# A change to a kernel

A Trainium2 kernel in raw Bass. Each change is traced through the code before it is run; then its result is given, and at the end why.

## The inputs

From the reference program:

~~~python
kernel_name = 'mk_gnn_preln_d2_gnn_r8_c8a63d'
~~~

The reference program's inputs, by name, type and shape:

~~~text
x: float32 [12500, 128]
src: int32 [400000]
dst: int32 [400000]
edge_type_8: int32 [400000]
edge_weight: float32 [400000]
L0_gnn_W1: float32 [257, 128]
L0_gnn_b1: float32 [128]
L0_gnn_W2: float32 [128, 128]
L0_gnn_b2: float32 [128]
L0_gnn_U1: float32 [256, 128]
L0_gnn_c1: float32 [128]
L0_gnn_U2: float32 [128, 128]
L0_gnn_c2: float32 [128]
L1_gnn_weight: float32 [4, 128, 128]
L1_gnn_w_comp: float32 [8, 4]
L1_gnn_root_weight: float32 [128, 128]
L1_gnn_bias: float32 [128]
~~~

## The kernel

This version passes the check below. Parts that the changes do not touch are left out, as marked.

~~~python
import concourse.bass as bass
from concourse import mybir
from contextlib import ExitStack
P = 128
GT = 4
GE = GT * P
GPI = 8
TPI = GT * GPI
# ... lines 9 to 15 stand in the diff
GPL = 16
LEAD = 4
PPL = GPL // 2
QUAD = 2
BANKS = 4
OCT = 4
BEHIND = 11
def after(eng, sem, n):
    if not (isinstance(n, int) and n <= 0):
        eng.wait_ge(sem, n)
def there(k):
    return not (isinstance(k, int) and k < 0)
def gnn(nc, x, dst, first, last, src_cols, dst_cols, next_cols, type_cols, w, W1, b1, W2, b2, U1, c1, U2, c2,
        basis, comp_t, root, bias, out, n_real):
    fp32, bf16, i32 = mybir.dt.float32, mybir.dt.bfloat16, mybir.dt.int32
    ALU, ACT, AX = mybir.AluOpType, mybir.ActivationFunctionType, mybir.AxisListType
    NP, D = x.shape
    NT = NP // P
    ET = src_cols.shape[1]
    EP = ET * P
    ITERS = ET // TPI
    NGRP = ITERS * GPI
    NPAIR = NGRP // 2
    NB, _, _ = basis.shape
    NR = comp_t.shape[1]
    CH = 7
    NCH = NT // CH
    CW = CH * P
    CA = 4 * P
    MP = 112
    MG = NGRP // MP
    HALF = 2 * GE
    EPS = 1e-5
    LOW = 3.0e38
    FAR = 2.0 ** 20
    assert NT % (2 * CH) == 0 and 7 * MG * GE // 2 <= NP and NGRP % MP == 0 and D == P and ITERS >= 3 and NCH >= 8
    p_tab = nc.dram_tensor("p_tab", (NP, D), fp32).ap()
    q_tab = nc.dram_tensor("q_tab", (NP + W, D), fp32).ap()
    h2_tab = nc.dram_tensor("h2_tab", (NP, D), fp32).ap()
    marks = nc.dram_tensor("marks", (2, EP), bf16).ap()
    relc_tab = nc.dram_tensor("relc_tab", (P, ET), bf16).ap()
    p_rows = p_tab.rearrange("(t p) d -> p t d", p=P)
    q_rows = q_tab[0:NP, :].rearrange("(t p) d -> p t d", p=P)
    h2_rows = h2_tab.rearrange("(t p) d -> p t d", p=P)
    x_rows = x.rearrange("(t p) d -> p t d", p=P)
    out_rows = out.rearrange("(t p) d -> p t d", p=P)
    ctx = ExitStack()
    def sem(name):
        return ctx.enter_context(nc.semaphore(name))
    def tensors(stack, tag=""):
        def sb(name, shape, dt):
            return stack.enter_context(nc.sbuf_tensor(name + tag, shape, dt))
        def ps(name, shape):
            return stack.enter_context(nc.psum_tensor(name + tag, shape, fp32))
        return sb, ps
    def row(v):
        return v.rearrange("(a n) -> a n", a=1)
    def col(v):
        return v.rearrange("(n a) -> n a", a=1)
    def flat(v):
        return v.rearrange("p a d -> p (a d)")
    def pairs(eng, step, lead=1):
        for i in range(lead):
            for u in range(2):
                step(i, u)
        with eng.Fori(lead, NCH // 2 - 1) as i:
            for u in range(2):
                step(i, u)
        for u in range(2):
            step(NCH // 2 - 1, u)
    def sweep(eng, step):
        for s in range(TURN):
            step(0, s)
        with eng.Fori(1, NGRP // TURN - 1) as i:
            for s in range(TURN):
                step(i, s)
        for s in range(TURN):
            step(NGRP // TURN - 1, s)
    def marks_memory(work):
        n = MG * GE
# ... lines 96 to 104 left out
    def marks_sync_store(sp, m, wide=False):
# ... lines 106 to 141 left out
    def marks_vector_places(dve, m, base_b, relc):
# ... lines 143 to 149 left out
        nc.vector.scalar_tensor_tensor(out=g3(relc), in0=g3(dcol), scalar=shift[:, 0:1],
                                       in1=base_b[:, :].unsqueeze(2).to_broadcast([P, NGRP, GT]),
# ... lines 152 to 159 left out
    with ctx:
# ... lines 161 to 163 left out
        idx0 = keep("idx0", [P, ET], i32)
        win = keep("win", [1, NGRP], i32)
# ... lines 166 to 187 left out
        with ExitStack() as ph:
# ... lines 189 to 220 left out
            with nc.Block() as block:
                @block.sync
                def _(sp):
# ... lines 224 to 230 left out
                    for k in range(NCH):
                        if k + FIRST < NCH:
                            load(k + FIRST)
                        if k + FIRST == NCH:
                            sp.dma_start(idx0[:, :], src_cols).then_inc(idx_loaded, 16)
# ... lines 236 to 258 left out
                        nc.scalar.activation(std[:, k % 2, :], mv[:, k % 2, :, 1], ACT.Sqrt, bias=epsc[:, 0:1], scale=1.0).then_inc(std_done, 1)
                    def norm(k):
                        act.wait_ge(scaled, k + 1)
                        if k >= 2:
                            act.wait_ge(h_transposed, k - 1)
                        for t in range(CH):
                            ins = nc.scalar.activation(hn[:, k % 2, t, :], xa[:, k * CH + t, :], ACT.Relu,
                                                       bias=nmr[:, k % 2, t:t + 1], scale=rstd[:, k % 2, t:t + 1])
                        ins.then_inc(normed, 1)
                    def keep(k):
                        act.wait_ge(h_transposed, k + 1)
                        nc.scalar.activation(hT[:, k * CW:(k + 1) * CW], psH[:, k % 2, 0:CW], ACT.Copy).then_inc(h_kept, 1)
                    deviation(0)
                    for k in range(NCH):
                        if k + 1 < NCH:
                            deviation(k + 1)
                        norm(k)
                        if k >= 1:
                            keep(k - 1)
                    keep(NCH - 1)
                @block.tensor
                def _(pe):
                    pe.wait_ge(ident_ready, 1)
                    pe.wait_ge(w1_loaded, 16)
                    def turn(k):
                        pe.wait_ge(normed, k + 1)
                        if k >= 2:
                            pe.wait_ge(h_kept, k - 1)
                        for t in range(CH):
                            ins = nc.tensor.transpose(psH[:, k % 2, t * P:(t + 1) * P], hn[:, k % 2, t, :], ident[:, :])
                        ins.then_inc(h_transposed, 1)
                    def project(k):
                        pe.wait_ge(h_kept, k + 1)
                        if k >= 2:
                            pe.wait_ge(p_copied, k - 1)
                        for t in range(CH):
                            a = k * CW + t * P
                            ins = nc.tensor.matmul(psP[:, k % 2, t * P:(t + 1) * P], hT[:, a:a + P], w1a[:, :], start=True, stop=True)
                        ins.then_inc(p_done, 1)
                    for k in range(NCH):
                        turn(k)
                        if k >= 1:
                            project(k - 1)
                    project(NCH - 1)
                @block.vector
                def _(dve):
                    nc.vector.memset(epsc[:, :], EPS).then_inc(eps_ready, 1)
                    def moments(k):
                        dve.wait_ge(x_loaded[k], 16)
                        for t in range(CH):
                            ins = nc.vector.bn_stats(stat[:, k % 2, t, :], xa[:, k * CH + t, :])
                        ins.then_inc(stats_done, 1)
                        dve.wait_ge(stats_done, k + 1)
                        for t in range(CH):
                            ins = nc.vector.bn_aggr(mv[:, k % 2, t, :], stat[:, k % 2, t, :])
                        ins.then_inc(moments_done, 1)
                    def scale(k):
                        dve.wait_ge(std_done, k + 1)
                        if k >= 2:
                            dve.wait_ge(normed, k - 1)
                        nc.vector.reciprocal(rstd[:, k % 2, :], std[:, k % 2, :]).then_inc(rstd_done, 1)
                        dve.wait_ge(rstd_done, k + 1)
                        dve.wait_ge(moments_done, k + 1)
                        nc.vector.scalar_tensor_tensor(out=nmr[:, k % 2, :], in0=mv[:, k % 2, :, 0], scalar=-1.0, in1=rstd[:, k % 2, :],
                                                       op0=ALU.mult, op1=ALU.mult).then_inc(scaled, 1)
                    def copy(k):
                        dve.wait_ge(p_done, k + 1)
                        if k >= 2:
                            dve.wait_ge(p_stored[k % 2], 16 * (k // 2))
                        nc.vector.tensor_copy(pr[:, k % 2, :], psP[:, k % 2, 0:CW]).then_inc(p_copied, 1)
                    moments(0)
                    moments(1)
                    for k in range(NCH):
                        scale(k)
                        if k >= 2:
                            copy(k - 2)
                        if k + 2 < NCH:
                            moments(k + 2)
                    copy(NCH - 2)
                    copy(NCH - 1)
# ... lines 339 to 345 stand in the diff
        rows_loaded = [sem(f"rows_loaded{n}") for n in range(GPI // 2)]
        onehot_ready = sem("onehot_ready")
        z_done = sem("z_done")
        relu_done = sem("relu_done")
        msg_done = sem("msg_done")
        scanned = sem("scanned")
        back_done = sem("back_done")
        picks_ready = sem("picks_ready")
        picked = sem("picked")
        added = sem("added")
        tail_loaded = sem("tail_loaded")
        place_ready = sem("place_ready")
        w1b_loaded = sem("w1b_loaded")
        pad_zeroed = sem("pad_zeroed")
        pad_stored = sem("pad_stored")
        lasts_loaded = sem("lasts_loaded")
        q_done = sem("q_done")
# ... lines 363 to 369 stand in the diff
            with nc.Block() as block:
                @block.gpsimd
                def _(pool):
                    pool.dma_reset()
                    for s in sems:
                        pool.sem_clear(s)
        def max_edges(tag, again, wide=False):
            WQ = W + wide
            with ExitStack() as ph:
                sb, ps = tensors(ph, tag)
                G = sb("G", [P, GPI, GT, D], fp32)
                Qw = sb("Qw", [WQ + 1, GPI, D], fp32)
                oh = sb("oh", [WQ + 1, GPI, GE], fp32)
                Z = sb("Z", [P, 2, GE], fp32)
                R = sb("R", [P, 2, GE], fp32)
                O = sb("O", [P, 2, GE], fp32)
                E = sb("E", [P, 2, GT, W], fp32)
                pl = sb("pl", [WQ, GPI // 2, HALF], bf16)
                mk = sb("mk", [P, GPI // 2, HALF], bf16)
                idxs = sb("idxs", [P, TURN, GT], i32)
                assert NGRP % TURN == 0
                w2 = sb("w2", [P, D], fp32)
                b1c = sb("b1c", [P, 1], fp32)
                b2b = sb("b2b", [P, D], fp32)
                place = sb("place", [P, 1], fp32)
                if wide:
                    tail = sb("tail", [1, NGRP], i32)
                psZ = ps("psZ", [P, 2, GE])
                psM = ps("psM", [P, 2, GE])
                psB = ps("psB", [P, 2, GE])
                psE = ps("psE", [P, 2, GE])
                opening = not again and not wide
                if opening:
                    w1b = sb("w1b", [P, D], fp32)
                    zrow = sb("zrow", [W, D], fp32)
                    relc = sb("relc", [P, ET], bf16)
                    base_b = sb("base_b", [P, NGRP], i32)
                    ends = sb("ends", [1, NGRP], i32)
                    m = marks_memory(work[:, :])
                    qrow = [flat(Z[:, :, :])[:, 0:CW], flat(O[:, :, :])[:, 0:CW]]
                    psQ = [flat(psM[:, :, :]), flat(psB[:, :, :])]
# ... lines 411 to 416 stand in the diff
                            sp.dma_start(ends[:, :], row(last)).then_inc(lasts_loaded, 16)
                            marks_sync_store(sp, m)
                            marks_sync_cols(sp, m)
                            sp.wait_ge(pad_zeroed, 1)
                            sp.dma_start(q_tab[NP:NP + W, :], zrow[:, :]).then_inc(pad_stored, 16)
                        for s in range(GPI):
                            sp.dma_start(Qw[WQ:WQ + 1, s, :], W1[2 * D:2 * D + 1, :]).then_inc(w1c_loaded, 16)
                        sp.dma_start(w2[:, :], W2).then_inc(consts_loaded, 16)
                        sp.dma_start(b1c[:, :], col(b1)).then_inc(consts_loaded, 16)
                        sp.dma_start(b2b[:, :], b2.partition_broadcast(P)).then_inc(consts_loaded, 16)
                        if wide:
                            sp.dma_start(tail[:, :], row(last)).then_inc(tail_loaded, 16)
                            sp.wait_ge(tail_loaded, 16)
                        if opening:
                            for u in range(2):
                                sp.wait_ge(q_stored[u], 16 * (NCH // 2))
                            sp.wait_ge(pad_stored, 16)
                            sp.wait_ge(marks_stored, 32)
                        def step(i, s):
                            k, r = TURN * i + s, s % GPI
# ... lines 437 to 442 stand in the diff
                                r1 = sp.value_load(tail[0:1, bass.ds(k, 1)], min_val=0, max_val=NP)
                                sp.dma_start(Qw[W:WQ, r, :], q_tab[bass.ds(r1, 1), :]).then_inc(rows_loaded[r // 2], 16)
                            if s % 2 == 0:
                                h = r // 2
                                sp.dma_start(oh[WQ:WQ + 1, r:r + 2, :].rearrange("p a e -> p (a e)"),
                                             row(w)[:, bass.ds(k * GE, HALF)]).then_inc(rows_loaded[h], 16)
                                if there(k - GPI):
                                    sp.wait_ge(scanned, k - GPI + 3)
                                    sp.nop(nofuse=True)
                                sp.dma_start(pl[:, h, :], marks[0, bass.ds(k * GE, HALF)].partition_broadcast(WQ)
                                             ).then_inc(places_loaded[h], 16)
                                sp.dma_start(mk[:, h, :], marks[1, bass.ds(k * GE, HALF)].partition_broadcast(P)
                                             ).then_inc(masks_loaded[h], 16)
                        sweep(sp, step)
                        if opening:
                            marks_sync_end(sp, relc[:, :])
                    @block.gpsimd
                    def _(pool):
                        if opening:
                            pool.memset(zrow[:, :], 0.0).then_inc(pad_zeroed, 1)
# ... lines 463 to 469 stand in the diff
                                pool.nop(nofuse=True)
                            for j in range(GT):
                                pool.indirect_dma_start(G[:, r, j, :], None, p_tab,
                                                        bass.IndirectOffsetOnAxis(ap=idxs[:, s, j:j + 1], axis=0)
                                                        ).then_inc(gathered[r], 16)
                        sweep(pool, step)
                    @block.tensor
                    def _(pe):
                        if opening:
                            pe.wait_ge(w1b_loaded, 16)
                            for k in range(NCH):
                                if k >= 2:
                                    pe.wait_ge(q_copied, k - 1)
                                for t in range(CH):
                                    a = k * CW + t * P
                                    ins = nc.tensor.matmul(psQ[k % 2][:, t * P:(t + 1) * P], hT[:, a:a + P], w1b[:, :],
                                                           start=True, stop=True)
                                ins.then_inc(q_done, 1)
                        pe.wait_ge(consts_loaded, 48)
                        pe.wait_ge(w1c_loaded, 16 * GPI)
                        def z(i, s):
                            k, b, r = TURN * i + s, s % 2, s % GPI
                            n = TURN // GPI * i + s // GPI
                            pe.wait_ge(gathered[r], 16 * GT * (n + 1))
                            for j in range(GT):
                                nc.tensor.matmul(psZ[:, b, j * P:(j + 1) * P], G[:, r, j, :], ident[:, :], is_transpose=True,
                                                 start=j == 0, stop=False)
                            pe.wait_ge(onehot_ready, k + 1)
                            if s % 2 == 0:
                                pe.wait_ge(rows_loaded[r // 2], 16 * (3 + 2 * wide) * (n + 1))
                            nc.tensor.matmul(psZ[:, b, :], Qw[:, r, :], oh[:, r, :], start=False, stop=True).then_inc(z_done, 1)
                        def msg(k, b):
                            pe.wait_ge(relu_done, k + 1)
                            nc.tensor.matmul(psM[:, b, :], w2[:, :], Z[:, b, :], start=True, stop=True).then_inc(msg_done, 1)
                        def back(k, b):
                            pe.wait_ge(scanned, k + 2)
                            for j in range(GT):
                                ins = nc.tensor.transpose(psB[:, b, j * P:(j + 1) * P], R[:, b, j * P:(j + 1) * P], ident[:, :])
                            ins.then_inc(back_done, 1)
                        def pick(k, b):
                            pe.wait_ge(picks_ready, k + 1)
                            for j in range(GT):
                                ins = nc.tensor.matmul(psE[:, b, 0:W], O[:, b, j * P:(j + 1) * P], E[:, b, j, :],
                                                       start=j == 0, stop=j == GT - 1)
                            ins.then_inc(picked, 1)
                        def step(i, s):
                            k = TURN * i + s
                            z(i, s)
                            if there(k - 1):
                                msg(k - 1, (s + 1) % 2)
                            if there(k - 2):
                                back(k - 2, s % 2)
                            if there(k - 3):
                                pick(k - 3, (s + 1) % 2)
                        sweep(pe, step)
                        msg(NGRP - 1, 1)
                        back(NGRP - 2, 0)
                        pick(NGRP - 3, 1)
                        back(NGRP - 1, 1)
                        pick(NGRP - 2, 0)
                        pick(NGRP - 1, 1)
                    @block.scalar
                    def _(act):
                        if opening:
                            for k in range(NCH):
                                act.wait_ge(q_done, k + 1)
                                if k >= 2:
                                    act.wait_ge(q_stored[k % 2], 16 * (k // 2))
                                nc.scalar.activation(qrow[k % 2], psQ[k % 2][:, 0:CW], ACT.Copy).then_inc(q_copied, 1)
                                act.wait_ge(q_copied, k + 1)
                                act.dma_start(q_rows[:, k * CH:(k + 1) * CH, :],
                                              qrow[k % 2].rearrange("p (t d) -> p t d", t=CH)).then_inc(q_stored[k % 2], 16)
                            for u in range(2):
                                act.wait_ge(q_stored[u], 16 * (NCH // 2))
                        act.wait_ge(consts_loaded, 48)
                        def step(i, s):
                            k, b = TURN * i + s, s % 2
                            act.wait_ge(z_done, k + 1)
                            if there(k - 2):
                                act.wait_ge(msg_done, k - 1)
                            nc.scalar.activation(Z[:, b, :], psZ[:, b, :], ACT.Relu, bias=b1c[:, 0:1]).then_inc(relu_done, 1)
                        sweep(act, step)
                    @block.vector
# ... lines 553 to 565 stand in the diff
                                dve.wait_ge(z_done, k - GPI + 1)
                            dve.wait_ge(places_loaded[r // 2], 16 * (TURN // GPI * i + s // GPI + 1))
                            nc.vector.tensor_scalar(oh[0:WQ, r, :], pl[:, r // 2, b * GE:(b + 1) * GE], place[0:WQ, 0:1], None,
                                                    ALU.is_equal).then_inc(onehot_ready, 1)
                        def scan(i, s):
                            k, b, r = TURN * i + s, s % 2, s % GPI
                            dve.wait_ge(masks_loaded[r // 2], 16 * (TURN // GPI * i + s // GPI + 1))
                            dve.wait_ge(msg_done, k + 1)
                            dve.wait_ge(scanned, k + 1)
                            if there(k - 2):
                                dve.wait_ge(back_done, k - 1)
                            nc.vector.tensor_tensor_scan(R[:, b, :], mk[:, r // 2, b * GE:(b + 1) * GE], psM[:, b, :],
                                                         R[:, 1 - b, GE - 1:GE], ALU.add, ALU.max).then_inc(scanned, 1)
                        def picks(k, b):
                            dve.wait_ge(back_done, k + 1)
                            if there(k - 2):
                                dve.wait_ge(picked, k - 1)
                            nc.vector.tensor_tensor(O[:, b, :].rearrange("p (j d) -> p j d", j=GT),
                                                    psB[:, b, :].rearrange("p (j d) -> p j d", j=GT),
                                                    b2b[:, :].unsqueeze(1).to_broadcast([P, GT, D]), ALU.add)
                            nc.vector.tensor_tensor(E[:, b, :, :], lane[:, :].unsqueeze(1).to_broadcast([P, GT, W]),
                                                    relL[:, bass.ds(k * GT, GT)].unsqueeze(2).to_broadcast([P, GT, W]),
                                                    ALU.is_equal).then_inc(picks_ready, 1)
                        def add(k, b):
                            dve.wait_ge(picked, k + 1)
                            after(dve, added, k)
                            dve.nop(nofuse=True)
# ... lines 593 to 600 stand in the diff
                            marks_vector_lasts(dve, m, relc[:, :], relL)
                            dve.wait_ge(marks_stored, 32)
                            dve.wait_ge(lasts_loaded, 16)
                            nc.vector.tensor_tensor(ends[:, :], ends[:, :], win[:, :], ALU.subtract).then_inc(pass_step, 1)
                            dve.wait_ge(pass_step, 1)
                            nc.vector.tensor_reduce(npass[0:1, 0:1], ends[:, :], AX.X, ALU.max).then_inc(pass_step, 1)
                            dve.wait_ge(pass_step, 2)
                            nc.vector.tensor_scalar(npass[0:1, 0:1], npass[0:1, 0:1], LOGW, None, ALU.logical_shift_right).then_inc(pass_step, 1)
                            dve.wait_ge(pass_step, 3)
                            nc.vector.tensor_scalar(npass[0:1, 0:1], npass[0:1, 0:1], 1.0, None, ALU.add).then_inc(pass_step, 1)
                            dve.wait_ge(pass_step, 4)
                        if not again:
                            nc.vector.memset(aggT[:, 0:NP + W], 0.0).then_inc(agg_zeroed, 1)
                        dve.wait_ge(place_ready, 1)
                        for s in range(HOT):
                            onehot(0, s)
                        dve.wait_ge(consts_loaded, 48)
                        if not again:
                            dve.wait_ge(agg_zeroed, 1)
                        def step(i, s):
# ... lines 621 to 628 stand in the diff
                                picks(k - 2, s % 2)
                            if there(k - 3):
                                add(k - 3, (s + 1) % 2)
                        sweep(dve, step)
                        scan(NGRP // TURN - 1, TURN - 1)
                        picks(NGRP - 2, 0)
                        add(NGRP - 3, 1)
                        picks(NGRP - 1, 1)
                        add(NGRP - 2, 0)
                        add(NGRP - 1, 1)
        win_moved = sem("win_moved")
        def move_windows(tag, relL=None, wide=False):
            with ExitStack() as ph:
                sb, _ = tensors(ph, tag)
                if relL is None:
                    spare = hT
                    relL = sb("relLm", [P, ET], bf16)
                else:
                    spare = sb("spare", [P, 7 * MG * GE // 2], fp32)
                relc = sb("relcm", [P, ET], bf16)
                base_b = sb("basem", [P, NGRP], i32)
                m = marks_memory(spare[:, :])
                with nc.Block() as block:
                    @block.sync
                    def _(sp):
                        marks_sync(sp, m, base_b)
                        marks_sync_store(sp, m, wide)
                        marks_sync_cols(sp, m)
                        marks_sync_end(sp, relc[:, :])
                    @block.vector
                    def _(dve):
                        step = 0 if wide else W
                        nc.vector.tensor_scalar(win[0:1, :], win[0:1, :], float(step), float(NP), ALU.add, ALU.min).then_inc(win_moved, 1)
                        nc.vector.tensor_scalar(shift[:, :], shift[:, :], -float(step), None, ALU.add).then_inc(shift_set, 1)
                        marks_vector(dve, m, wide)
                        marks_vector_places(dve, m, base_b, relc[:, :])
                        marks_vector_lasts(dve, m, relc[:, :], relL)
        def enter():
            for eng in (nc.sync, nc.gpsimd, nc.tensor, nc.scalar, nc.vector):
                eng.nop(nofuse=True)
        def passes():
            return nc.values_load(npass[0:1, 0:1], min_val=1, max_val=NP // W + 1)
        max_edges("", False)
        more = passes()
        with nc.If(more > 1):
            enter()
            clear(mark_sems + edge_sems)
            move_windows("_w", relL, True)
            max_edges("_w", False, True)
            with nc.Fori(1, more):
                clear(mark_sems + edge_sems)
                move_windows("_a", relL)
                max_edges("_a", True)
        nc.end_ifs()
        estack.close()
        xkeep, _ = tensors(ctx)
        xa = xkeep("xa", [P, NT, D], fp32)
        with ExitStack() as ph:
            sb, ps = tensors(ph)
            u1 = sb("u1", [P, 2, D], fp32)
            u2 = sb("u2", [P, D], fp32)
            rootw = sb("rootw", [P, D], fp32)
            c1c = sb("c1c", [P, 1], fp32)
            biasc = sb("biasc", [P, 1], fp32)
            c2b = sb("c2b", [P, D], fp32)
            epsd = sb("epsd", [P, 1], fp32)
            y1 = sb("y1", [P, CW], fp32)
            hn2 = sb("hn2", [P, 2, CH, D], fp32)
            hs2 = sb("hs2", [P, CW], fp32)
            hr2 = sb("hr2", [P, 2, CW], fp32)
            sq2 = sb("sq2", [P, CW], fp32)
            xsum2 = sb("xsum2", [P, CH], fp32)
            xvar2 = sb("xvar2", [P, CH], fp32)
            std2 = sb("std2", [P, CH], fp32)
            rs2 = sb("rs2", [P, CH], fp32)
            psA = ps("psA", [P, 1024])
            psY = ps("psY", [P, 1024])
            psX = ps("psX", [P, 1024])
            psR = ps("psR", [P, 1024])
            x_first = sem("x_first")
# ... lines 709 to 731 left out
            with nc.Block() as block:
                @block.sync
                def _(sp):
# ... lines 735 to 738 left out
                    def step(i, u):
                        k = 2 * i + u
                        sp.wait_ge(h2_rowed, k + 1)
                        sp.dma_start(h2_rows[:, bass.ds(k * CH, CH), :],
# ... lines 743 to 747 left out
                def _(pe):
                    pe.wait_ge(wts_loaded, 16 * len(loads))
                    def first_layer(k):
                        after(pe, y1_relu, k)
                        for a, n in ((0, CA), (CA, CW - CA)):
                            nc.tensor.matmul(psY[:, a:a + n], u1[:, 0, :], hT[:, bass.ds(k * CW + a, n)], start=True, stop=False)
                            ins = nc.tensor.matmul(psY[:, a:a + n], u1[:, 1, :], aggT[:, bass.ds(k * CW + a, n)], start=False, stop=True)
# ... lines 755 to 774 left out
                    def step(i, u):
                        k = 2 * i + u
                        first_layer(k)
                        if there(k - 3):
                            root_term(k - 3)
                        second_layer(k)
                        if there(k - 2):
# ... lines 782 to 789 left out
                def _(act):
# ... lines 791 to 810 left out
                    def keep_root(k):
                        act.wait_ge(root_done, k + 1)
                        nc.scalar.activation(aggT[:, bass.ds(k * CW, CW)], psR[:, 0:CW], ACT.Identity,
                                             bias=biasc[:, 0:1]).then_inc(root_kept, 1)
                    def step(i, u):
                        k = 2 * i + u
                        update(k)
                        if there(k - 1):
                            square(k - 1, 1 - u)
                        if there(k - 3):
                            keep_root(k - 3)
                        if there(k - 1):
                            deviation(k - 1)
                        if there(k - 2):
# ... lines 825 to 834 left out
                def _(dve):
# ... lines 836 to 839 left out
                    def update(k, u):
                        xc = xa[:, bass.ds(k * CH, CH), :]
# ... lines 842 to 849 left out
                        if there(k - 2):
# ... lines 851 to 864 left out
                    def step(i, u):
                        k = 2 * i + u
                        update(k, u)
                        if there(k - 1):
                            scale(k - 1, 1 - u)
                        variance(k)
                        if isinstance(k, int) and k == 1:
# ... lines 872 to 888 left out
        def sum_edges(tag):
            with ExitStack() as ph:
                sb, ps = tensors(ph, tag)
                L1I = NGRP // GPL
                GN, SN = GPL * GT * D, 2 * 2 * GT * NB * W
                NOCT = NPAIR // OCT
                assert NGRP % GPL == 0 and L1I >= 3 and GN + SN <= NT * P
# ... lines 896 to 917 left out
                idxs = sb("idxs1", [P, GPL, GT], i32)
                psA = ps("psA1", [P, BANKS, 2 * NB * W])
                psV = ps("psV1", [P, 2, OCT * 2 * W])
                with nc.Block() as block:
                    @block.sync
                    def _(sp):
# ... lines 924 to 926 left out
                        def step(i, q):
                            if q % OCT == 0:
                                c, n = q // OCT, 2 * i + q // OCT
                                if there(n - 2):
                                    sp.wait_ge(hot_ready, OCT * (n - 2) + OCT)
                                    sp.nop(nofuse=True)
                                sp.dma_start(typ[:, c, :], type_cols[:, bass.ds(n * TPI, TPI)]).then_inc(kinds_loaded[c], 16)
                                sp.dma_start(relc[:, c, :], relc_tab[:, bass.ds(n * TPI, TPI)]).then_inc(kinds_loaded[c], 16)
                        rounds(sp, step)
                    @block.gpsimd
                    def _(pool):
                        pool.iota(rel_no[:, :], pattern=[[1, NR]], base=0, channel_multiplier=0,
                                  allow_small_or_imprecise_dtypes=True).then_inc(l1_iota, 1)
                        def step(i, q):
# ... lines 941 to 944 left out
                            if there(p - PPL):
                                pool.wait_ge(pair_done, p - PPL + 1)
                                pool.nop(nofuse=True)
                            for s in range(2 * q, 2 * q + 2):
                                for j in range(GT):
                                    pool.indirect_dma_start(G[:, s, j, :], None, h2_tab,
                                                            bass.IndirectOffsetOnAxis(ap=idxs[:, s, j:j + 1], axis=0)
# ... lines 952 to 954 left out
                    def _(pe):
                        pe.wait_ge(l1_consts, 16 * (NB + 1))
                        def sums(i, q):
                            p, b = PPL * i + q, q % BANKS
                            if there(p - BANKS):
# ... lines 960 to 973 left out
                        def step(i, q):
                            p = PPL * i + q
                            ins = sums(i, q)
                            if q % OCT == OCT - 1 and there(p - 2 * OCT + 1):
# ... lines 978 to 993 left out
                    def _(dve):
                        dve.wait_ge(l1_consts, 16 * (NB + 1))
                        dve.wait_ge(l1_iota, 1)
                        def indices(i, q):
                            p = PPL * i + q
                            if there(p - PPL):
                                for n in range(q, q + QUAD):
                                    dve.wait_ge(l1_gathered[n], 16 * 2 * GT * i)
                            dve.nop(nofuse=True)
                            nc.vector.tensor_copy(idxs[:, 2 * q:2 * (q + QUAD), :].rearrange("p s j -> p (s j)"),
                                                  idx0[:, bass.ds(p * 2 * GT, QUAD * 2 * GT)]).then_inc(l1_idx_ready, 1)
# ... lines 1005 to 1017 left out
                        def select(i, q):
                            p = PPL * i + q
                            c, t = q // PPI, q % PPI * 2 * GT
                            if there(p - 2):
# ... lines 1022 to 1027 left out
                            if there(p - 4):
# ... lines 1029 to 1036 left out
                        def add(k, o, g):
# ... lines 1038 to 1040 left out
                            r0 = dve.value_load(win[0:1, bass.ds(k, 1)], min_val=0, max_val=NP)
                            to = aggT[:, bass.ds(r0, W)]
                            c = g // 8 % 2
                            nc.vector.tensor_tensor(to, psV[:, c, g % 8 * W:(g % 8 + 1) * W], to, ALU.add).then_inc(l1_added, 1)
                        for q in range(0, LEAD, QUAD):
                            indices(0, q)
                        def step(i, q):
                            p = PPL * i + q
                            if q % QUAD == 0 and not (isinstance(p, int) and p + LEAD >= NPAIR):
                                indices(i + (q + LEAD) // PPL, (q + LEAD) % PPL)
# ... lines 1051 to 1053 left out
                            if there(p - BEHIND):
# ... lines 1055 to 1058 left out
                        for k in range(2 * (NPAIR - BEHIND), NGRP):
# ... lines 1060 to 1087 left out
        with ExitStack() as ph:
# ... lines 1089 to 1095 left out
            with nc.Block() as block:
                @block.scalar
                def _(act):
                    def step(i, u):
                        k = 2 * i + u
                        if there(k - 2):
                            act.wait_ge(ra_transposed, k - 1)
                        nc.scalar.activation(ra[:, u, :], aggT[:, bass.ds(k * CW, CW)], ACT.Relu).then_inc(ra_done, 1)
                    pairs(act, step)
                @block.tensor
                def _(pe):
                    def step(i, u):
                        k = 2 * i + u
                        pe.wait_ge(ra_done, k + 1)
                        if there(k - 2):
# ... lines 1111 to 1116 left out
                def _(dve):
                    def step(i, u):
                        k = 2 * i + u
                        dve.wait_ge(ra_transposed, k + 1)
                        xc = xa[:, bass.ds(k * CH, CH), :]
# ... lines 1122 to 1124 left out
                def _(sp):
                    def step(i, u):
                        k = 2 * i + u
                        sp.wait_ge(x2_done, k + 1)
                        sp.dma_start(out_rows[:, bass.ds(k * CH, CH), :], xa[:, bass.ds(k * CH, CH), :]).then_inc(out_stored, 16)
                    pairs(sp, step)
                    sp.wait_ge(out_stored, 16 * NCH)
_INS = ['x', 'dst', 'first', 'last', 'src_cols', 'dst_cols', 'next_cols', 'type_cols', 'w', 'W1', 'b1', 'W2', 'b2', 'U1', 'c1',
        'U2', 'c2', 'basis', 'comp_t', 'root', 'bias']
def kernel(x, src, dst, edge_type_8, edge_weight, L0_gnn_W1, L0_gnn_b1, L0_gnn_W2, L0_gnn_b2, L0_gnn_U1, L0_gnn_c1,
# ... lines 1135 to 1149 left out
    ins = {
        'x': np.pad(x, ((0, n_pad - n), (0, 0))), 'dst': np.pad(dst_pad, (1, 0), constant_values=-1),
        'first': dst_pad[::GE], 'last': dst_pad[GE - 1::GE], 'src_cols': columns(padded(src, 0)), 'dst_cols': columns(dst_pad),
# ... lines 1153 to 1167 left out
~~~

## The check

Each version is built for the chip and then run in the instruction-level simulator with its race detector on. The run must end, and the outputs must be finite and agree with the reference within bounds. A version can fail by a data race, a semaphore race, a deadlock, NaN or inf, wrong values, a read of memory that it has not written, or a refusal by the build. The simulator fills memory that was never written with NaN and refuses most reads of bytes that still belong to an earlier tile.

## Change 1, to the kernel above

~~~diff
--- before.py
+++ after.py
@@ -9,7 +9,6 @@
 PPI = GPI // 2
 TURN = 2 * GPI
 BATCH = 4
-AHEAD = 12
 HOT = 2
 LOGW = 6
 W = 1 << LOGW
@@ -339,7 +338,7 @@
         consts_loaded = sem("consts_loaded")
         w1c_loaded = sem("w1c_loaded")
         agg_zeroed = sem("agg_zeroed")
-        idx_ready = sem("idx_ready")
+        idx_loaded0 = [sem(f"idx_loaded0_{n}") for n in range(TURN // BATCH)]
         gathered = [sem(f"gathered{n}") for n in range(GPI)]
         places_loaded = [sem(f"places_loaded{n}") for n in range(GPI // 2)]
         masks_loaded = [sem(f"masks_loaded{n}") for n in range(GPI // 2)]
@@ -363,7 +362,7 @@
         q_copied = sem("q_copied")
         q_stored = [sem(f"q_stored{n}") for n in range(2)]
         pass_step = sem("pass_step")
-        edge_sems = [tail_loaded, place_ready, consts_loaded, w1c_loaded, agg_zeroed, idx_ready, *gathered, *rows_loaded, *places_loaded,
+        edge_sems = [tail_loaded, place_ready, consts_loaded, w1c_loaded, agg_zeroed, *idx_loaded0, *gathered, *rows_loaded, *places_loaded,
                      *masks_loaded, onehot_ready, z_done, relu_done, msg_done, scanned, back_done,
                      picks_ready, picked, added]
         def clear(sems):
@@ -411,6 +410,11 @@
                 with nc.Block() as block:
                     @block.sync
                     def _(sp):
+                        def indices(k, s):
+                            sp.dma_start(idxs[:, s:s + BATCH, :].rearrange("p s j -> p (s j)"),
+                                         src_cols[:, bass.ds(k * GT, BATCH * GT)]).then_inc(idx_loaded0[s // BATCH], 16)
+                        for s in range(0, TURN, BATCH):
+                            indices(s, s)
                         if opening:
                             sp.dma_start(w1b[:, :], W1[D:2 * D, :]).then_inc(w1b_loaded, 16)
                             marks_sync(sp, m, base_b)
@@ -437,6 +441,8 @@
                             if there(k - GPI):
                                 sp.wait_ge(z_done, k - GPI + 1 + (s % 2 == 0))
                             sp.nop(nofuse=True)
+                            if s % BATCH == BATCH - 1 and there(k - TURN + BATCH) and not (isinstance(k, int) and k + 2 * BATCH >= NGRP):
+                                indices(k + BATCH + 1, (s + BATCH + 1) % TURN)
                             r0 = sp.value_load(win[0:1, bass.ds(k, 1)], min_val=0, max_val=NP)
                             sp.dma_start(Qw[0:W, r, :], q_tab[bass.ds(r0, W), :]).then_inc(rows_loaded[r // 2], 16)
                             if wide:
@@ -463,7 +469,7 @@
                         def step(i, s):
                             k, r = TURN * i + s, s % GPI
                             if s % BATCH == 0:
-                                pool.wait_ge(idx_ready, TURN // BATCH * i + s // BATCH + 1)
+                                pool.wait_ge(idx_loaded0[s // BATCH], 16 * (i + 1))
                                 pool.nop(nofuse=True)
                             if there(k - GPI):
                                 pool.wait_ge(z_done, k - GPI + 1)
@@ -553,13 +559,6 @@
                     def _(dve):
                         nc.vector.tensor_scalar(place[:, :], pidx[:, :], W - 0.5, None, ALU.min).then_inc(place_ready, 1)
                         nc.vector.memset(R[:, 1, :], 0.0).then_inc(scanned, 1)
-                        def indices(i, s):
-                            k = TURN * i + s
-                            if there(k - TURN):
-                                for r in range(s % GPI, s % GPI + BATCH):
-                                    dve.wait_ge(gathered[r], 16 * GT * (TURN // GPI * (i - 1) + s // GPI + 1))
-                            nc.vector.tensor_copy(idxs[:, s:s + BATCH, :].rearrange("p s j -> p (s j)"),
-                                                  idx0[:, bass.ds(k * GT, BATCH * GT)]).then_inc(idx_ready, 1)
                         def onehot(i, s):
                             k, b, r = TURN * i + s, s % 2, s % GPI
                             if there(k - GPI):
@@ -593,8 +592,6 @@
                             r0 = dve.value_load(win[0:1, bass.ds(k, 1)], min_val=0, max_val=NP)
                             to = aggT[:, bass.ds(r0, W)]
                             nc.vector.tensor_tensor(to, psE[:, b, 0:W], to, ALU.add).then_inc(added, 1)
-                        for s in range(0, AHEAD, BATCH):
-                            indices(0, s)
                         if opening:
                             marks_vector(dve, m)
                             marks_vector_places(dve, m, base_b, relc[:, :])
@@ -621,8 +618,6 @@
                             k = TURN * i + s
                             if not (isinstance(k, int) and k + HOT >= NGRP):
                                 onehot(i + (s + HOT) // TURN, (s + HOT) % TURN)
-                            if s % BATCH == 0 and not (isinstance(k, int) and k + AHEAD >= NGRP):
-                                indices(i + (s + AHEAD) // TURN, (s + AHEAD) % TURN)
                             if there(k - 1):
                                 scan(i - (s == 0), (s + TURN - 1) % TURN)
                             if there(k - 2):
~~~

### Trace

1. The hunks in order.
 - Hunk 1 drops `AHEAD = 12`.
 - Hunk 2 replaces the semaphore `idx_ready` by a list `idx_loaded0` of TURN // BATCH = 16 // 4 = 4 semaphores.
 - Hunk 3 puts that list into `edge_sems`.
 - Hunk 4 adds `indices(k, s)` on the sync engine: a DMA from `src_cols` (DRAM) into `idxs[:, s:s+4, :]` (SBUF, i32), +16 on `idx_loaded0[s // 4]`, with four preloads.
 - Hunk 5 adds the refill inside the sync `step`, under `s % BATCH == BATCH - 1` and two bounds.
 - Hunk 6 changes the gpsimd wait to `idx_loaded0[s // BATCH]` at `16 * (i + 1)`.
 - Hunks 7 to 9 remove the vector engine's `indices`, its opening calls and its calls in `step`.

2. Hunk 1, names. Every printed use of `AHEAD` was in hunks 8 and 9, and both are removed. `LEAD` is the other phase's constant. Nothing printed refers to `AHEAD` any more.

3. Hunks 2 and 3, semaphore life. The names `idx_loaded0_0` to `idx_loaded0_3` differ from the first phase's `idx_loaded`. Does a later pass start with stale counts? `clear(mark_sems + edge_sems)` runs before each `max_edges("_w"...)` and `max_edges("_a"...)`, and the list is starred into `edge_sems`. The count grows by three; the total cannot be formed from the printed lines.

4. Hunk 4, operands. `idxs` is `[P, TURN, GT]` i32. The destination slice, rearranged to `p (s j)`, is [128, 16]; the source `src_cols[:, bass.ds(k * GT, 16)]` is [128, 16] with ET columns. `idx0` was filled from `src_cols` with a plain sync DMA and has type i32, so the bytes agree. Both ends lie in DRAM or SBUF, which DMA reaches. The preloads are `indices(0,0)`, `(4,4)`, `(8,8)`, `(12,12)`, so each of the four semaphores reaches 16. They are the first writes of `idxs`, and the gathers wait for them. How the preceding block ends is in left-out lines, so nothing is rested on it.

5. Hunk 5, which trips refill. The condition is `s % BATCH == BATCH - 1 and there(k - TURN + BATCH) and not (isinstance(k, int) and k + 2 * BATCH >= NGRP)`. `there(k - 16 + 4)` is `there(k - 12)`, which is false for an integer k below 12. In `sweep`, the first turn calls `step(0, s)` with Python integers, so k = s there.
 - k = 3: `there(-9)`, false, no refill. The target would have been batch 8, already preloaded.
 - k = 7: `there(-5)`, false. The target would have been batch 12, already preloaded.
 - k = 11: `there(-1)`, false. The target would have been `indices(16, (11 + 5) % 16)` = `indices(16, 0)`.
 - k = 15: `there(3)`, true: `indices(20, 4)`.

6. The preloads cover groups 0 to 15, and the first refill covers 20 to 23. Is batch 16 to 19 loaded anywhere else? Slot 0 is refilled only when (s + 5) % 16 = 0, that is at s = 11. In turn 0 that is k = 11, which was skipped. In turn 1 it is k = 27, which loads `indices(32, 0)`, the batch for turn 2. The vector copy that used to supply batch 16 (s = 4 with AHEAD 12) is removed by hunk 9. So no instruction loads batch 16.

7. Hunk 6, the consequence on gpsimd. At i = 1, s = 0 the line `pool.wait_ge(idx_loaded0[s // BATCH], 16 * (i + 1))` asks for `idx_loaded0[0]` >= 32. That semaphore holds 16 from the preload. The only next increment is the refill at k = 27 on the sync engine. Can the sync engine reach k = 27 while gpsimd is held at k = 16?

8. The sync `step` waits `sp.wait_ge(z_done, k - GPI + 1 + (s % 2 == 0))` for k >= 8. With gpsimd held before group 16, gathers exist for groups 0 to 15 only. The tensor engine's `z(1, 0)` has n = TURN // GPI * 1 + 0 = 2 and waits `gathered[0]` >= 16 * 4 * 3 = 192. Groups 0 and 8 give 128. So `z_done` stops at 16.
 - Sync k = 22 wants 22 - 8 + 1 + 1 = 16, which is met.
 - Sync k = 23 wants 16, which is met.
 - Sync k = 24 wants 24 - 8 + 1 + 1 = 18, which is never met.

 The refill stands at k = 27, beyond that wait. The sync engine waits for `z_done`, the tensor engine waits for `gathered[0]`, gpsimd waits for `idx_loaded0[0]`, and its increment stands behind the sync engine's own wait. The cycle closes.

9. Is the second turn certain to exist? `NGRP % MP == 0` with MP = 112 gives NGRP >= 112, and `NGRP % TURN == 0` holds, so at least seven turns run. Group 16 is the first trip of `Fori(1, NGRP // TURN - 1)`, and no data value affects it.

10. The remaining refills. A middle trip, k = 35 (i = 2, s = 3), is `indices(40, 8)`; the earlier occupants of slot 8 are groups 24 to 27. The wait asks `z_done` >= 35 - 8 + 1 = 28, so z of groups 24 to 27 is done, and each z waited for its `gathered` count, hence the gathers had finished with those indices. The distance between a refill and its readers is safe. In the last turn, s = 3 gives k + 8 = NGRP - 5, which loads `indices(NGRP - 8, 8)`; s = 7 gives NGRP - 1, which loads `indices(NGRP - 4, 12)`; s = 11 gives NGRP + 3, and the refill is skipped. The tail is complete.

11. Could a race appear before the hang? The one refill reached before it is `indices(20, 4)` at k = 15, after `z_done` >= 8, so the gathers of groups 4 to 7, which used slots 4 to 7, have landed. The Trainium skill's DMA page says two DMAs in flight on one semaphore can satisfy a wait early; here each batch slot has its own semaphore and its first load was consumed before the second is issued, so that danger does not arise.

12. Hunks 7 to 9, waits removed. The vector engine's `dve.wait_ge(gathered[r], ...)` protected only its own copy into `idxs`. Its neighbours `onehot`, `scan`, `picks` and `add` keep their own waits on `z_done`, `masks_loaded`, `msg_done` and so on, so nothing printed leaned on the removed one.

13. Weighing. One fault stands: the lower bound `there(k - TURN + BATCH)` is one too strict, drops the refill at k = 11, and leaves slot 0 one increment short at the start of the second turn. It is independent of timing and holds on every schedule. No earlier fault is visible in the printed lines. The forecast is that the first `max_edges` stops for ever with gpsimd at group 16 and the sync engine at group 24.

Verdict before the run: it deadlocks (chance of passing: 3 in 100).

### Result

The version deadlocked.

~~~text
DeadlockException: Deadlock detected!
simulate(): machine quiescent with 13 timeline(s) still parked — deadlock:
  Core 0: SP waits for DVE, DVE waits for PE, PE waits for PL, PL waits for SP.
  The program has branches, so an instruction said to be still to come may never run.
  Core 0: SP is stuck at I-1455 (EventSemaphore, just before kernel.py:458): scanned (Sem174) is 16 and must be >= 17. DVE I-4597 (TensorScalarPtr, kernel.py:576) would add 1, but comes 2 instructions after I-4593, where DVE is stuck; 130 more instructions would add to it.
  Core 0: DVE is stuck at I-4593 (EventSemaphore, just before kernel.py:576): msg_done (Sem173) is 15 and must be >= 16. PE I-3191 (Matmult, kernel.py:509) would add 1, but comes 7 instructions after I-3177, where PE is stuck; 128 more instructions would add to it.
  Core 0: PE is stuck at I-3177 (Matmult, kernel.py:501): gathered0 (Sem150) is 128 and must be >= 192. PL I-2277 (DMACopy, kernel.py:478) would add 16, but comes 4 instructions after I-2268, where PL is stuck; 63 more instructions would add to it.
  Core 0: PL is stuck at I-2268 (EventSemaphore): idx_loaded0_0 (Sem146) is
~~~

## Trying a fix

Steps 5 to 8 found this: `there(k - TURN + BATCH)` skips k = 11. PE needs `gathered0` 192, has 128; PL's line is cut at `idx_loaded0_0`. SP stops at k = 22, not step 8's 24: `scanned` 16 is below 22 - 8 + 3 = 17, as DVE's `msg_done` is 15 of 16.

~~~diff
--- before.py
+++ after.py
@@ -442,5 +442,5 @@
                                 sp.wait_ge(z_done, k - GPI + 1 + (s % 2 == 0))
                             sp.nop(nofuse=True)
-                            if s % BATCH == BATCH - 1 and there(k - TURN + BATCH) and not (isinstance(k, int) and k + 2 * BATCH >= NGRP):
+                            if s % BATCH == BATCH - 1 and there(k - TURN + BATCH + 1) and not (isinstance(k, int) and k + 2 * BATCH >= NGRP):
                                 indices(k + BATCH + 1, (s + BATCH + 1) % TURN)
                             r0 = sp.value_load(win[0:1, bass.ds(k, 1)], min_val=0, max_val=NP)
~~~

At k = 11 the bound becomes `there(0)`, so `indices(16, 0)` brings the first semaphore to 32; k = 7 gives `there(-4)` and still skips. The new DMA follows `z_done` >= 4, so the gathers of groups 0 to 3 have finished with slots 0 to 3. Later refills and the tail keep their bounds. What remains is a second fault that the deadlock hid, in later turns or in repeated passes over left-out lines; none is visible in the printed ones. Chance of passing: 91 in 100.

The patched version passed the check.

The run confirms that the patched version ends with correct outputs and no race reported, on the simulator; it was not run on a chip. The patch cures the fault: the missing refill is issued, behind the waits that the sync engine already had. It adds no wait and gives up no part of the change. The forecast's hidden second fault did not appear. The printed lines show no other place to mend.

## Why change 1 failed

The deciding rule is in the code: an increment queued behind a wait that depends on it never comes. Before the change, the vector engine's `indices` at k = 4 supplied batch 16, from `k + AHEAD`, so no batch fell between its opening calls and its calls in `step`. A chip would hang too (not run); the Trainium skill's hang page lists unsatisfiable semaphore waits as a cause.

The trace in hindsight. Steps 5 and 6 decided it, and the cause is the real one.

Step 8 is false where it closes the ring on the sync engine: "The sync engine waits for `z_done`". Its count of 18 at k = 24 is right, but the engine never gets there. It stops earlier, at k = 22, on `scanned`; the step left out `sp.wait_ge(scanned, k - GPI + 3)` and the vector engine's link.

Step 13 repeats this: "the sync engine at group 24"; the value is 22.

Step 11 is false in "The one refill reached before it is `indices(20, 4)` at k = 15": k = 19 also issues `indices(24, 8)`, its `z_done` wait of 12 being met. That refill is safe too, since z of groups 8 to 11 is then done.

Step 4 set aside left-out lines without resting on them.

To carry over. When a ring's refill moves to another engine with a preload, compute the first refill that the guard admits and match it to the first batch not preloaded; then follow every wait that the refilling engine meets before the next refill of that slot.
